# A change to a kernel

A Trainium2 kernel in raw Bass. Each change is traced through the code before it is run; then its result is given, and at the end why.

## The kernel

This version passes the check below. Parts that the changes do not touch are left out, as marked.

~~~python
import concourse.bass as bass
from concourse import mybir
from contextlib import ExitStack
import struct
SIZE = (8, 24)
FIRST = (0, 8)
G = max(SIZE)
MOVED = 8
def lora_prompt_pool_kernel(
    nc: bass.Bass,
    x_n: bass.AP,
    x_t: bass.AP,
    w_pack: bass.AP,
    a_nat: bass.AP,
    b_nat: bass.AP,
    b1: bass.AP,
    ids: bass.AP,
    kinds_g: bass.AP,
    out: bass.AP,
    sizes,
):
    fp32 = mybir.dt.float32
# ... lines 23 to 25 left out
    ALU = mybir.AluOpType
    ACT = mybir.ActivationFunctionType
    B, S, D, L, R, A = sizes
    P = 128
    NS = S // P
    ND = D // P
    NT = 3
    V = 4
    RING = 8
    NG = len(SIZE)
    NR = 16
    VY = 8
    REP = 3
    TL = (REP - 1) * R
    TH = REP * R
    K = TH + 2
    F0 = 64
    M = 128
    DZ = D + 2
    NEG = -1e30
    BIG = 1e38
    LOG2E = 1.4426950408889634
    ROUND = 12582912.0
# ... lines 49 to 51 left out
    NUDGE = 6e-5 / LN2
    R0 = 10
    LEAD = 4
    ON_POOL = [b for b in range(B) if b % 2 == 1 and (b < 16 or b in (19, 29, 31))]
    EARLY = (17, 19, 21, 23, 26, 29)
    SLOTS = [b % 2 if b < R0 else (b - R0) % 3 for b in range(B)]
    FREED_BY = [max([a for a in range(b) if SLOTS[a] == SLOTS[b]], default=None) for b in range(B)]
    MINUS_TWO = struct.unpack("<f", struct.pack("<I", 0xBF80BF80))[0]
    ONE_TWO = struct.unpack("<f", struct.pack("<I", 0x3F803F80))[0]
    NUDGE_TWO = struct.unpack("<f", struct.pack("<I", 0x38B538B5))[0]
    ctx = ExitStack()
    with ctx:
        def sb(name, shape, dt=fp32):
            return ctx.enter_context(nc.sbuf_tensor(name, shape, dt))
        def sem(name):
            return ctx.enter_context(nc.semaphore(name))
        x1 = sb("x1", [P, B, NS, DZ])
        xT = sb("xT", [P, RING, ND, S])
        tanh = sb("tanh", [2 * A, V, S])
        tT = sb("tT", [P, V, S], f32r)
        q = sb("q", [P, V, NS, S], f32r)
        yh = sb("yh", [P, VY, NS, DZ], f32r)
        yl = sb("yl", [P, VY, NS, DZ], f32r)
        o = sb("o", [P, V, NS, D])
        w_in = sb("w_in", [P, ND * L * R + ND * A + L * ND * R + ND * L + 1])
        a_in = sb("a_in", [L * R, D])
        b_in = o[0:K, 2:4, :, :].rearrange("p v c d -> p (v c d)")
        wall = sb("wall", [P, L, ND, M])
        wsel = sb("wsel", [P, V, ND, M])
        hB = sb("hB", [K, L * D], f32r)
        rB = o[0:K, 0:2, :, :].rearrange("p v c d -> p (v c d)")
        wallB = sb("wallB", [P, L, D], f32r)
# ... lines 84 to 87 left out
        ones = sb("ones", [P, P])
        spare = sb("spare", [P, 1])
        own = sb("own", [L * R, L])
        fold = sb("fold", [L * R, L, A])
        biasL = sb("biasL", [L + 1, M])
        hot = sb("hot", [L + 1, 2, B])
        bias = sb("bias", [P, B])
        ids_i = sb("ids_i", [L, 2, B], i32)
        ids_f = sb("ids_f", [L, 2, B])
        part = sb("part", [P, 1])
        low = sb("low", [F0, 1])
# ... lines 99 to 119 left out
        g_col = sb("g_col", [P, NG, NS, G])
        zc = sb("zc", [P, 2, NS])
        carry = sb("carry", [P, 2, NS * D])
        rz = sb("rz", [P, 2, NS])
        lB = w_in[:, 0:ND * L * R].rearrange("p (c k) -> p c k", c=ND)
        at = ND * L * R
        w1 = w_in[:, at:at + ND * A].rearrange("p (c a) -> p c a", c=ND)
        at += ND * A
        lAT = w_in[:, at:at + L * ND * R].rearrange("p (l c r) -> p l c r", l=L, c=ND)
        at += L * ND * R
        embT = w_in[:, at:at + ND * L].rearrange("p (c l) -> p c l", c=ND)
        at += ND * L
        v2 = w_in[:, at:at + 1]
        psum = ctx.enter_context(nc.psum_tensor("psum", [P, 8, 512], fp32))
        bank = [psum[:, i, :] for i in range(8)]
        proj_ps = [bank[2], bank[3], bank[0]]
        lora_ps = [bank[4], bank[5], bank[1]]
        score_ps = [bank[6], bank[7]]
        turn_ps = bank[6]
        arg_ps = [bank[0], bank[1]]
        pool_ps = [psum[:, 2 + 2 * k:4 + 2 * k, :] for k in range(3)]
        w_loaded = sem("w_loaded")
        a_loaded = sem("a_loaded")
        b_loaded = sem("b_loaded")
# ... lines 144 to 147 left out
        x_loaded = [sem(f"x_loaded{k}") for k in range(B // 2)]
        consts = sem("consts")
        ident_ready = sem("ident_ready")
        signs_ready = sem("signs_ready")
# ... lines 152 to 161 left out
        bias_mm = sem("bias_mm")
        bias_in = sem("bias_in")
        bias_ready = sem("bias_ready")
        counted = sem("counted")
        cnt_ready = sem("cnt_ready")
        tab_ready = sem("tab_ready")
        hB_ready = sem("hB_ready")
        rB_ready = sem("rB_ready")
        wallB_ready = sem("wallB_ready")
        tT_ones = sem("tT_ones")
        link_d = sem("link_d")
        w_selected = sem("w_selected")
        projected = sem("projected")
        th_ready = sem("th_ready")
        tanh_ready = sem("tanh_ready")
        t_ready = sem("t_ready")
        lora_done = sem("lora_done")
        scored = sem("scored")
        x1_ready = sem("x1_ready")
        carried = sem("carried")
# ... lines 182 to 191 left out
        g_ready = sem("g_ready")
# ... lines 193 to 197 left out
        yh_ready = sem("yh_ready")
        yl_ready = sem("yl_ready")
        pooled = sem("pooled")
# ... lines 201 to 205 left out
        def group(b):
            return 1 if b >= FIRST[1] else 0
        def local(b):
            return b - FIRST[group(b)]
        def on_pool(b):
            return b in ON_POOL
        def pool_adds(b):
            return len([a for a in ON_POOL if a < b])
        def wait_bank(eng, b):
            if on_pool(b):
                eng.wait_ge(carried, pool_adds(b) + 1)
            else:
                eng.wait_ge(x1_ready, b - pool_adds(b) + 1)
        def wait_x1(eng, b):
            if on_pool(b):
# ... lines 221 to 271 left out
        def _(pool):
# ... lines 273 to 312 left out
            def language(b):
                return pool.value_load(ids_i[0:1, 0, b:b + 1], min_val=0, max_val=L - 1)
            def select(b, lang):
                if b >= V:
                    pool.wait_ge(projected, b - V + 1)
                nc.gpsimd.tensor_copy(wsel[:, b % V, :, :], wall[:, bass.ds(lang, 1), :, :].rearrange("p a c n -> p (a c) n")
                                      ).then_inc(w_selected, 1)
            def n_parts(g):
                pool.wait_ge(n_whole, g + 1)
                of = slice(0, SIZE[g])
                nc.gpsimd.tensor_copy(n_part[of, g, 0, :], n_row[of, g, :]).then_inc(parts_link, 1)
                pool.wait_ge(parts_link, 2 * g + 1)
                nc.gpsimd.tensor_tensor(n_part[of, g, 1, :], n_row[of, g, :], n_part[of, g, 0, :], ALU.subtract).then_inc(n_ready, 1)
# ... lines 326 to 331 left out
            def mask_part(n):
                c, t = n // NT, n % NT
                compare, base, step = ((ALU.is_ge, -c * P, 1), (ALU.is_ge, c * P, -1), (ALU.not_equal, c * P, -1))[t]
                nc.gpsimd.affine_select(out=mask[:, t, c, :], in_=mask[:, t, c, :], compare_op=compare, fill=NEG,
                                        base=base, pattern=[[step, S]], channel_multiplier=-step).then_inc(mask_ready, 1)
            def add_lora(b):
                k = pool_adds(b)
                pool.wait_ge(carried, k + 1)
                pool.wait_ge(x_loaded[b // 2], 16)
                nc.gpsimd.tensor_tensor(x1[:, b, :, 0:D], carry[:, k % 2, :].rearrange("p (c d) -> p c d", c=NS), x1[:, b, :, 0:D],
                                        ALU.add).then_inc(x1_pool, 1)
            pool.wait_ge(ids_loaded, 16)
            first = language(0)
            pool.wait_ge(wall_ready, 3)
            for b in range(B):
                select(b, first if b == 0 else language(b))
                if b == 0:
                    nc.gpsimd.affine_select(out=identb[:], in_=ones[:], compare_op=ALU.is_equal, fill=0.0, base=0,
                                            pattern=[[-1, P]], channel_multiplier=1).then_inc(ident_ready, 1)
                if b == 1:
                    nc.gpsimd.memset(mask[:].rearrange("p t c n -> p (t c n)").bitcast(fp32), NUDGE_TWO).then_inc(mask_ready, 1)
                    pool.wait_ge(mask_ready, 1)
                if 2 <= b < 2 + NT * NS:
                    mask_part(b - 2)
                if b >= 8 and on_pool(b - 7):
                    add_lora(b - 7)
                if b == 18:
                    n_parts(0)
                if b == 20:
                    m_parts(0)
            add_lora(B - 3)
            n_parts(1)
# ... lines 364 to 366 left out
        def _(pe):
            def language(b):
                return pe.value_load(ids_i[0:1, 0, b:b + 1], min_val=0, max_val=L - 1)
            def kind_of(b):
                return pe.value_load(ids_i[0:1, 1, b:b + 1], min_val=0, max_val=NT - 1)
            def project(b):
                if b % 2 == 0:
                    pe.wait_ge(xT_loaded[b // 2 % (RING // 2)], 16 * (b // RING + 1))
                pe.wait_ge(w_selected, b + 1)
                if b >= 3:
                    pe.wait_ge(tanh_ready, b - 2)
                    pe.wait_ge(t_ready, b - 2)
                for c in range(ND):
                    last = nc.tensor.matmul(proj_ps[b % 3][:, 0:S], wsel[:, b % V, c, :], xT[:, b % RING, c, :],
                                            start=(c == 0), stop=(c == ND - 1))
                last.then_inc(projected, 1)
            def expand(b, lang):
                pe.wait_ge(t_ready, b + 1)
                if b >= 3:
                    wait_bank(pe, b - 3)
                for s in range(NS):
                    last = nc.tensor.matmul(lora_ps[b % 3][:, s * D:(s + 1) * D], tT[:, b % V, s * P:(s + 1) * P],
                                            wallB[:, bass.ds(lang, 1), :].rearrange("p a n -> p (a n)"), start=True, stop=True)
                last.then_inc(lora_done, 1)
            def score(b):
                pe.wait_ge(tanh_ready, b + 1)
                g, k = group(b), local(b) // 2
                if b == FIRST[1] + 1:
                    pe.wait_ge(cnt_ready, 1)
                nc.tensor.matmul(score_ps[g][:, 0:S], strip[:, G - 2 - 2 * k:G - 2 - 2 * k + P], tanh[:, b // 2 % V, :],
                                 start=(k == 0), stop=(k == SIZE[g] // 2 - 1)).then_inc(scored, 2)
            def keep_warm(n):
                for _ in range(n):
                    nc.tensor.matmul(bank[7][:, :], nc.const_aps.tensor(1.0, (P, P), bf16),
                                     nc.const_aps.tensor(1.0, (P, NS * S), bf16), start=True, stop=True)
# ... lines 402 to 407 left out
            def turn_g(g):
                pe.wait_ge(g_row_ready, g + 1)
                n = SIZE[g]
                for s in range(NS):
                    last = nc.tensor.transpose(turn_ps[:, s * n:(s + 1) * n], g_row[0:n, g, s * P:(s + 1) * P], ident[0:n, 0:n])
                last.then_inc(g_turned, 1)
            def argument(b, kind):
                if b % MOVED == 0:
                    pe.wait_ge(moved[b // MOVED], 64)
                if b == 0:
                    pe.wait_ge(mask_ready, 1 + NT * NS)
                    pe.wait_ge(ident_ready, 4)
                    pe.wait_ge(t_ready, B - 2)
                    pe.wait_ge(tanh_ready, B - 2)
                if b == 1:
                    wait_bank(pe, B - 3)
                if b >= 2:
                    pe.wait_ge(q_ready, b - 1)
                nc.tensor.matmul(arg_ps[b % 2][:, :], identb[:],
                                 mask[:, bass.ds(kind, 1), :, :].rearrange("p a c n -> p (a c n)"),
                                 start=True, stop=False)
                for s in range(NS):
                    last = nc.tensor.matmul(arg_ps[b % 2][:, s * S:(s + 1) * S], n_arg[:, b % NR, s * P:(s + 1) * P],
                                            m_arg[:, b % NR, :], start=False, stop=(s == NS - 1))
                last.then_inc(arg_ready, 1)
            def pool_rows(b):
                pe.wait_ge(q_ready, b + 1)
                pe.wait_ge(yl_ready, b + 1)
                if b == 0:
                    pe.wait_ge(tanh_ready, B)
                    pe.wait_ge(t_ready, B)
                if b == 1:
                    wait_bank(pe, B - 2)
                    wait_bank(pe, B - 1)
# ... lines 442 to 446 left out
                for j in range(NS):
                    for s in range(NS):
                        for k, part_y in enumerate((yh, yl)):
                            last = nc.tensor.matmul(pool_ps[SLOTS[b]][:, j, 0:DZ], q[:, b % V, s, j * P:(j + 1) * P],
                                                    part_y[:, b % VY, s, :], start=(s + k == 0), stop=(s + k == NS))
                last.then_inc(pooled, 1)
            keep_warm(7)
            pe.wait_ge(w_loaded, 16)
            for c in range(ND):
                last = nc.tensor.matmul(bank[0][0:L * R, 0:A], lB[:, c, :], w1[:, c, :], start=(c == 0), stop=(c == ND - 1))
            last.then_inc(G_done, 1)
            keep_warm(2)
            pe.wait_ge(a_loaded, 16)
            pe.wait_ge(G_ready, 1)
            for c in range(ND):
                nc.tensor.matmul(bank[2 + c][:, 0:L * A], a_in[:, c * P:(c + 1) * P],
                                 fold[:].rearrange("k l a -> k (l a)"), start=True, stop=True).then_inc(folded, 1)
            for c in range(ND):
                last = nc.tensor.matmul(bank[1][0:L, 0:A], embT[:, c, :], w1[:, c, :], start=(c == 0), stop=(c == ND - 1))
            last.then_inc(bias_mm, 1)
            keep_warm(2)
            pe.wait_ge(bias_in, 2)
            pe.wait_ge(b1_loaded, 16)
            nc.tensor.matmul(bank[1][:, 128:128 + B], biasL[:], hot[:, 0, :], start=True, stop=True).then_inc(bias_mm, 1)
            keep_warm(1)
            pe.wait_ge(strip_ready, 2)
            langs, kinds = [], []
            for b in range(B - 1):
                project(b)
                if B - 7 <= b < B - 4:
                    langs.append(language(b + 4))
                elif B - 4 <= b < B - 2:
                    kinds.append(kind_of(b - B + 4))
                if b == 2:
                    pe.wait_ge(wallB_ready, 1)
                    pe.wait_ge(tT_ones, 1)
                if b >= 2:
                    expand(b - 2, language(b - 2))
                if b == 4:
                    count()
                if b >= 3 and b % 2 == 1:
                    score(b - 2)
                if b == 15:
                    turn_g(0)
            project(B - 1)
            expand(B - 3, langs[0])
            score(B - 3)
            argument(0, kinds[0])
            expand(B - 2, langs[1])
            score(B - 1)
            expand(B - 1, langs[2])
            argument(1, kinds[1])
            for b in range(B):
                pool_rows(b)
# ... lines 501 to 503 left out
                    turn_g(1)
        @block.scalar
        def _(act):
            act.dma_start(a_in[:], a_nat).then_inc(a_loaded, 16)
            act.dma_start(b_in, b_nat).then_inc(b_loaded, 16)
            act.wait_ge(consts, 1)
            nc.scalar.activation(spare[:], ones[:, 0:1], ACT.Tanh)
            act.wait_ge(bias_in, 1)
            act.dma_start(biasL[L:L + 1, F0:F0 + A], b1).then_inc(b1_loaded, 16)
            act.dma_start(kindr_i[:], kinds_g).then_inc(kinds_loaded, 16)
            act.wait_ge(w_loaded, 16)
# ... lines 515 to 518 left out
            for h in range(2):
                nc.scalar.copy(strip[h * A:(h + 1) * A, G - 2 + h:G - 1 + h], v2[h * A:(h + 1) * A, :]).then_inc(strip_ready, 1)
            nc.scalar.activation(m_arg[:].rearrange("p g n -> p (g n)").bitcast(fp32), ones[:, 0:1].to_broadcast([P, NR * S // 2]),
                                 ACT.Copy, scale=0.0).then_inc(arg_zero, 1)
            act.wait_ge(b_loaded, 16)
            nc.scalar.copy(hB[:], b_in).then_inc(hB_ready, 1)
            act.wait_ge(bias_mm, 2)
            nc.scalar.copy(bias[:], bank[1][:, 128:128 + B]).then_inc(bias_ready, 1)
            act.wait_ge(bias_ready, 1)
            act.wait_ge(tT_ones, 1)
            act.wait_ge(tails_ready, 3)
            def high_t(b):
                act.wait_ge(projected, b + 1)
                if b >= V:
                    act.wait_ge(lora_done, b - V + 1)
                nc.scalar.copy(tT[0:TH, b % V, :], proj_ps[b % 3][0:TH, 0:S]).then_inc(th_ready, 1)
            def squash(b):
                if b >= 2 * V:
                    act.wait_ge(scored, b // 2 * 2 - 2 * V + 2)
                h = b % 2
                nc.scalar.activation(tanh[h * A:(h + 1) * A, b // 2 % V, :], proj_ps[b % 3][F0:F0 + A, 0:S], ACT.Tanh,
                                     bias=bias[F0:F0 + A, b:b + 1]).then_inc(tanh_ready, 1)
            def whole(g):
                act.wait_ge(scored, FIRST[g] + SIZE[g])
                of = slice(0, SIZE[g])
                nc.scalar.activation(n_row[of, g, :], score_ps[g][of, 0:S], ACT.Identity, bias=rounds[of, 0:1], scale=LOG2E
                                     ).then_inc(n_link, 1)
                act.wait_ge(n_link, g + 1)
                nc.scalar.activation(n_row[of, g, :], n_row[of, g, :], ACT.Identity, bias=rounds[of, 1:2]).then_inc(n_whole, 1)
            def grow(g):
                act.wait_ge(f_ready, g + 1)
                nc.scalar.activation(g_row[0:SIZE[g], g, :], f_row[0:SIZE[g], g, :], ACT.Exp).then_inc(g_row_ready, 1)
            def column(g):
                act.wait_ge(g_turned, g + 1)
                n = SIZE[g]
                nc.scalar.copy(g_col[:, g, :, 0:n], turn_ps[:, 0:NS * n].rearrange("p (c b) -> p c b", c=NS)).then_inc(g_ready, 1)
            def high_y(b):
                if b in FIRST:
                    act.wait_ge(g_ready, group(b) + 1)
                wait_x1(act, b)
                if b >= VY:
                    act.wait_ge(pooled, b - VY + 1)
                for s in range(NS):
                    last = nc.scalar.activation(yh[:, b % VY, s, :], x1[:, b, s, :], ACT.Copy,
                                                scale=g_col[:, group(b), s, local(b):local(b) + 1])
                last.then_inc(yh_ready, 1)
            def powers(b):
                act.wait_ge(arg_ready, b + 1)
                if b >= V:
                    act.wait_ge(pooled, b - V + 1)
                nc.scalar.activation(q[:, b % V, :, :].rearrange("p c n -> p (c n)"), arg_ps[b % 2][:], ACT.Exp, scale=LN2
                                     ).then_inc(q_ready, 1)
            def take(b):
                k = pool_adds(b)
                act.wait_ge(lora_done, b + 1)
                if k >= 2:
                    act.wait_ge(x1_pool, k - 1)
                nc.scalar.copy(carry[:, k % 2, :], lora_ps[b % 3][:]).then_inc(carried, 1)
            for b in range(B):
                high_t(b)
                squash(b)
                if b == 5:
                    act.wait_ge(counted, 1)
                    nc.scalar.copy(cnt[:].rearrange("p b c -> p c b"), bank[7][:, 0:NS * B].rearrange("p (c b) -> p c b", c=NS)
                                   ).then_inc(cnt_ready, 1)
                if b >= 3 and on_pool(b - 3) and b < B:
                    take(b - 3)
                if b == 10:
                    whole(0)
                if b == 14:
                    grow(0)
                if b == 16:
                    column(0)
                if b in EARLY:
                    high_y(EARLY.index(b))
            take(B - 3)
            powers(0)
            whole(1)
            take(B - 1)
            powers(1)
            for b in range(len(EARLY), FIRST[1]):
                high_y(b)
            for b in range(B):
                if b + 2 < B:
                    powers(b + 2)
# ... lines 604 to 610 left out
        def _(dve):
            linked = [0]
            def link(ins):
                linked[0] += 1
                ins.then_inc(link_d, 1)
                dve.wait_ge(link_d, linked[0])
            nc.vector.memset(biasL[:], 0.0).then_inc(bias_in, 1)
            link(nc.vector.memset(hot[:], 1.0))
            nc.vector.memset(pre[:, :, 0:1], -BIG)
            nc.vector.memset(suf[:, :, S:S + 1], -BIG)
            nc.vector.memset(tT[:].bitcast(fp32), 1.0).then_inc(tT_ones, 1)
            nc.vector.memset(wallB[:].bitcast(fp32), 0.0).then_inc(rB_ready, 1)
            dve.wait_ge(G_done, 1)
            dve.wait_ge(ident_ready, 3)
            nc.vector.tensor_tensor(fold[:], bank[0][0:L * R, 0:A].rearrange("p (l a) -> p l a", l=1).to_broadcast([L * R, L, A]),
                                    own[:].rearrange("p (l a) -> p l a", a=1).to_broadcast([L * R, L, A]), ALU.mult
                                    ).then_inc(G_ready, 1)
            dve.wait_ge(ids_loaded, 16)
            link(nc.vector.tensor_copy(ids_f[:], ids_i[:]))
            nc.vector.tensor_scalar(hot[0:L, :, :], ids_f[:], part[0:L, :], None, ALU.is_equal)
            for c in range(ND):
                dve.wait_ge(folded, c + 1)
                if c == 0:
                    dve.wait_ge(tails_ready, 1)
                nc.vector.tensor_tensor(wall[:, :, c, F0:F0 + A], bank[2 + c][:, 0:L * A].rearrange("p (l a) -> p l a", l=L),
                                        w1[:, c:c + 1, :].to_broadcast([P, L, A]), ALU.add).then_inc(wall_ready, 1)
            dve.wait_ge(bias_mm, 1)
            nc.vector.tensor_copy(biasL[0:L, F0:F0 + A], bank[1][0:L, 0:A]).then_inc(bias_in, 1)
            dve.wait_ge(b_loaded, 16)
            dve.wait_ge(signs_ready, 1)
            nc.vector.tensor_scalar(rB, b_in, low[0:K, :], None, ALU.mult).then_inc(rB_ready, 1)
            dve.wait_ge(hB_ready, 1)
            dve.wait_ge(rB_ready, 2)
            nc.vector.scalar_tensor_tensor(wallB[0:K, :, :].rearrange("p l d -> p (l d)"), hB[:].bitcast(fp32),
                                           sign[0:K, :], rB, ALU.mult, ALU.add).then_inc(wallB_ready, 1)
            def low_t(b):
                dve.wait_ge(th_ready, b + 1)
                nc.vector.tensor_tensor(tT[TL:TH, b % V, :], proj_ps[b % 3][TL:TH, 0:S], tT[TL:TH, b % V, :].bitcast(fp32),
                                        ALU.subtract).then_inc(t_ready, 1)
            def add_lora(b):
                dve.wait_ge(x_loaded[b // 2], 16)
                dve.wait_ge(lora_done, b + 1)
                nc.vector.tensor_tensor(x1[:, b, :, 0:D], lora_ps[b % 3][:].rearrange("p (c d) -> p c d", c=NS),
                                        x1[:, b, :, 0:D], ALU.add).then_inc(x1_ready, 1)
            def caps(n):
                if n == 0:
                    dve.wait_ge(kinds_loaded, 16)
                    dve.wait_ge(tails_ready, 3)
                    link(nc.vector.tensor_copy(kindr[:], kindr_i[:]))
                elif n == 1:
                    link(nc.vector.tensor_tensor(cap[:], kindr[:].rearrange("p (t g) -> p t g", t=1).to_broadcast([G, NT, NG]),
                                                 forbidden[:].rearrange("p (t g) -> p t g", g=1).to_broadcast([G, NT, NG]),
                                                 ALU.is_equal))
                else:
                    link(nc.vector.tensor_scalar(cap[:], cap[:], -2 * BIG, BIG, ALU.mult, ALU.add))
            def fraction(g, n):
                of = slice(0, SIZE[g])
                if n == 0:
                    dve.wait_ge(n_whole, g + 1)
                    nc.vector.scalar_tensor_tensor(f_row[of, g, :], n_row[of, g, :], -LN2_HI, score_ps[g][of, 0:S],
                                                   ALU.mult, ALU.add).then_inc(f_link, 1)
                else:
                    dve.wait_ge(f_link, g + 1)
                    nc.vector.scalar_tensor_tensor(f_row[of, g, :], n_row[of, g, :], -LN2_LO, f_row[of, g, :], ALU.mult, ALU.add
                                                   ).then_inc(f_ready, 1)
# ... lines 676 to 692 left out
            def low_y(b, s):
                if b >= B:
                    return
                if s == 0:
                    dve.wait_ge(yh_ready, b + 1)
                    if b >= VY:
                        dve.wait_ge(pooled, b - VY + 1)
                ins = nc.vector.scalar_tensor_tensor(yl[:, b % VY, s, :], x1[:, b, s, :],
                                                     g_col[:, group(b), s, local(b):local(b) + 1], yh[:, b % VY, s, :].bitcast(fp32),
                                                     ALU.mult, ALU.subtract)
                if s == NS - 1:
                    ins.then_inc(yl_ready, 1)
            def clear(n):
                if n < 4:
                    nc.vector.memset(n_arg[:, n * (NR // 4):(n + 1) * (NR // 4), :].rearrange("p g n -> p (g n)").bitcast(fp32),
                                     MINUS_TWO).then_inc(arg_clear, 1)
                else:
                    part_of = ((0, 5), (5, 10), (10, NR))[n - 4]
                    dve.wait_ge(arg_zero, 1)
                    nc.vector.memset(m_arg[0:2, part_of[0]:part_of[1], :].rearrange("p g n -> p (g n)").bitcast(fp32), ONE_TWO
                                     ).then_inc(arg_clear, 1)
            dve.wait_ge(tT_ones, 1)
            for b in range(B):
                low_t(b)
                if b < 7:
                    clear(b)
                if 7 <= b < 10:
                    caps(b - 7)
                if b in (12, 13):
                    fraction(0, b - 12)
                if 14 <= b < 18:
                    maximum(0, b - 14)
                if b - 2 in EARLY:
                    for s in range(NS):
                        low_y(EARLY.index(b - 2), s)
                if b >= 2 and not on_pool(b - 2):
                    add_lora(b - 2)
            add_lora(B - 2)
            def divide(b, k):
                dve.wait_ge(r_ready, k)
                if b >= V:
# ... lines 734 to 768 left out
            for b in range(R0):
# ... lines 770 to 777 left out
                elif b == 2:
                    maximum(1, 2)
                    maximum(1, 3)
                    for s in range(NS):
                        low_y(len(EARLY), s)
                elif b == 3:
                    for s in range(NS):
                        low_y(len(EARLY) + 1, s)
            for b in range(R0, B - 2, 2):
                k += 1
                output_pair(b, k)
# ... lines 789 to 791 left out
_NAMES = ['x', 'itok_B_0_2', 'itok_B_0_3', 'L0_cond_lora_A', 'L0_cond_lora_B', 'L0_cond_lang_embed',
          'L1_cond_W1', 'L1_cond_b1', 'L1_cond_v']
def laid_out(inputs, np):
    x, kind, lang, lA, lB, emb, w1, b1, v = (np.asarray(inputs[n]) for n in _NAMES)
    B, S, D = x.shape
    L, R, _ = lA.shape
    A = w1.shape[1]
    P = 128
    ND = D // P
    arrays = {
        "x_n": x.reshape(B, S // P, P, D).transpose(2, 0, 1, 3),
        "x_t": x.reshape(B, S, ND, P).transpose(3, 0, 2, 1),
        "w_pack": np.concatenate([
            lB.reshape(L, ND, P, R).transpose(2, 1, 0, 3).reshape(P, -1),
            w1.reshape(ND, P, A).transpose(1, 0, 2).reshape(P, -1),
            lA.reshape(L, R, ND, P).transpose(3, 0, 2, 1).reshape(P, -1),
            emb.reshape(L, ND, P).transpose(2, 1, 0).reshape(P, -1),
            np.concatenate([v, v]).reshape(P, 1),
        ], axis=1),
        "a_nat": lA.reshape(L * R, D),
# ... lines 812 to 818 left out
def kernel(**inputs):
# ... lines 820 to 825 left out
    B, S, D = sizes[:3]
    args = [nc.dram_tensor(f"in_{k}", a.shape, _mybir.dt.from_np(a.dtype), kind="ExternalInput").ap() for k, a in arrays.items()]
    out = nc.dram_tensor("out", (128, B, S // 128, D), _mybir.dt.float32, kind="ExternalOutput").ap()
# ... lines 829 to 833 left out
~~~

## The check

Each version is built for the chip and then run in the instruction-level simulator with its race detector on. The run must end, and the outputs must be finite and agree with the reference within bounds. A version can fail by a data race, a semaphore race, a deadlock, NaN or inf, wrong values, a read of memory that it has not written, or a refusal by the build. The simulator fills memory that was never written with NaN and refuses most reads of bytes that still belong to an earlier tile.

## Change 1, to the kernel above

~~~diff
--- before.py
+++ after.py
@@ -52,8 +52,9 @@
     NUDGE = 6e-5 / LN2
     R0 = 10
     LEAD = 4
-    ON_POOL = [b for b in range(B) if b % 2 == 1 and (b < 16 or b in (19, 29, 31))]
-    EARLY = (17, 19, 21, 23, 26, 29)
+    NP = B // 2
+    EARLY_STEP = 8
+    ON_POOL = (9, 11, 13, 15, 29, 31)
     SLOTS = [b % 2 if b < R0 else (b - R0) % 3 for b in range(B)]
     FREED_BY = [max([a for a in range(b) if SLOTS[a] == SLOTS[b]], default=None) for b in range(B)]
     MINUS_TWO = struct.unpack("<f", struct.pack("<I", 0xBF80BF80))[0]
@@ -74,7 +75,7 @@
         yl = sb("yl", [P, VY, NS, DZ], f32r)
         o = sb("o", [P, V, NS, D])
         w_in = sb("w_in", [P, ND * L * R + ND * A + L * ND * R + ND * L + 1])
-        a_in = sb("a_in", [L * R, D])
+        a_in = sb("a_in", [P, D])
         b_in = o[0:K, 2:4, :, :].rearrange("p v c d -> p (v c d)")
         wall = sb("wall", [P, L, ND, M])
         wsel = sb("wsel", [P, V, ND, M])
@@ -88,9 +89,9 @@
         ones = sb("ones", [P, P])
         spare = sb("spare", [P, 1])
         own = sb("own", [L * R, L])
-        fold = sb("fold", [L * R, L, A])
-        biasL = sb("biasL", [L + 1, M])
-        hot = sb("hot", [L + 1, 2, B])
+        fold = sb("fold", [P, L, A])
+        biasL = sb("biasL", [P, M])
+        hot = sb("hot", [P, 2, B])
         bias = sb("bias", [P, B])
         ids_i = sb("ids_i", [L, 2, B], i32)
         ids_f = sb("ids_f", [L, 2, B])
@@ -121,19 +122,19 @@
         zc = sb("zc", [P, 2, NS])
         carry = sb("carry", [P, 2, NS * D])
         rz = sb("rz", [P, 2, NS])
-        lB = w_in[:, 0:ND * L * R].rearrange("p (c k) -> p c k", c=ND)
-        at = ND * L * R
-        w1 = w_in[:, at:at + ND * A].rearrange("p (c a) -> p c a", c=ND)
-        at += ND * A
+        WC = L + L * R + A
+        chunk = w_in[:, 0:ND * WC].rearrange("p (c k) -> p c k", c=ND)
+        embT = chunk[:, :, 0:P]
+        lB = chunk[:, :, L:L + P]
+        w1 = chunk[:, :, L + L * R:WC]
+        at = ND * WC
         lAT = w_in[:, at:at + L * ND * R].rearrange("p (l c r) -> p l c r", l=L, c=ND)
         at += L * ND * R
-        embT = w_in[:, at:at + ND * L].rearrange("p (c l) -> p c l", c=ND)
-        at += ND * L
         v2 = w_in[:, at:at + 1]
         psum = ctx.enter_context(nc.psum_tensor("psum", [P, 8, 512], fp32))
         bank = [psum[:, i, :] for i in range(8)]
-        proj_ps = [bank[2], bank[3], bank[0]]
-        lora_ps = [bank[4], bank[5], bank[1]]
+        proj_ps = [bank[2], bank[3]]
+        lora_ps = [psum[:, 0:2, :], psum[:, 4:6, :]]
         score_ps = [bank[6], bank[7]]
         turn_ps = bank[6]
         arg_ps = [bank[0], bank[1]]
@@ -166,6 +167,8 @@
         cnt_ready = sem("cnt_ready")
         tab_ready = sem("tab_ready")
         hB_ready = sem("hB_ready")
+        pads_ready = sem("pads_ready")
+        wallB_clear = sem("wallB_clear")
         rB_ready = sem("rB_ready")
         wallB_ready = sem("wallB_ready")
         tT_ones = sem("tT_ones")
@@ -211,6 +214,8 @@
             return b in ON_POOL
         def pool_adds(b):
             return len([a for a in ON_POOL if a < b])
+        def lora_of(b):
+            return lora_ps[b // 2 % 2][:, b % 2, :]
         def wait_bank(eng, b):
             if on_pool(b):
                 eng.wait_ge(carried, pool_adds(b) + 1)
@@ -341,23 +346,22 @@
                 nc.gpsimd.tensor_tensor(x1[:, b, :, 0:D], carry[:, k % 2, :].rearrange("p (c d) -> p c d", c=NS), x1[:, b, :, 0:D],
                                         ALU.add).then_inc(x1_pool, 1)
             pool.wait_ge(ids_loaded, 16)
-            first = language(0)
+            first = [language(b) for b in range(V)]
             pool.wait_ge(wall_ready, 3)
             for b in range(B):
-                select(b, first if b == 0 else language(b))
-                if b == 0:
+                select(b, first[b] if b < V else language(b))
+                if b == 3:
                     nc.gpsimd.affine_select(out=identb[:], in_=ones[:], compare_op=ALU.is_equal, fill=0.0, base=0,
                                             pattern=[[-1, P]], channel_multiplier=1).then_inc(ident_ready, 1)
-                if b == 1:
                     nc.gpsimd.memset(mask[:].rearrange("p t c n -> p (t c n)").bitcast(fp32), NUDGE_TWO).then_inc(mask_ready, 1)
                     pool.wait_ge(mask_ready, 1)
-                if 2 <= b < 2 + NT * NS:
-                    mask_part(b - 2)
+                if 4 <= b < 4 + NT * NS:
+                    mask_part(b - 4)
                 if b >= 8 and on_pool(b - 7):
                     add_lora(b - 7)
-                if b == 18:
+                if b == 16:
                     n_parts(0)
-                if b == 20:
+                if b == 21:
                     m_parts(0)
             add_lora(B - 3)
             n_parts(1)
@@ -373,25 +377,25 @@
                 if b % 2 == 0:
                     pe.wait_ge(xT_loaded[b // 2 % (RING // 2)], 16 * (b // RING + 1))
                 pe.wait_ge(w_selected, b + 1)
-                if b >= 3:
+                if b >= 4 and b % 2 == 0:
                     pe.wait_ge(tanh_ready, b - 2)
-                    pe.wait_ge(t_ready, b - 2)
+                    pe.wait_ge(t_ready, b // 2 - 1)
                 for c in range(ND):
-                    last = nc.tensor.matmul(proj_ps[b % 3][:, 0:S], wsel[:, b % V, c, :], xT[:, b % RING, c, :],
+                    last = nc.tensor.matmul(proj_ps[b // 2 % 2][:, b % 2 * S:(b % 2 + 1) * S], wsel[:, b % V, c, :], xT[:, b % RING, c, :],
                                             start=(c == 0), stop=(c == ND - 1))
                 last.then_inc(projected, 1)
             def expand(b, lang):
-                pe.wait_ge(t_ready, b + 1)
-                if b >= 3:
-                    wait_bank(pe, b - 3)
+                pe.wait_ge(t_ready, b // 2 + 1)
+                if b >= 4:
+                    wait_bank(pe, b - 4)
                 for s in range(NS):
-                    last = nc.tensor.matmul(lora_ps[b % 3][:, s * D:(s + 1) * D], tT[:, b % V, s * P:(s + 1) * P],
+                    last = nc.tensor.matmul(lora_of(b)[:, s * D:(s + 1) * D], tT[:, b % V, s * P:(s + 1) * P],
                                             wallB[:, bass.ds(lang, 1), :].rearrange("p a n -> p (a n)"), start=True, stop=True)
                 last.then_inc(lora_done, 1)
             def score(b):
-                pe.wait_ge(tanh_ready, b + 1)
+                pe.wait_ge(tanh_ready, b + 2)
                 g, k = group(b), local(b) // 2
-                if b == FIRST[1] + 1:
+                if b == FIRST[1]:
                     pe.wait_ge(cnt_ready, 1)
                 nc.tensor.matmul(score_ps[g][:, 0:S], strip[:, G - 2 - 2 * k:G - 2 - 2 * k + P], tanh[:, b // 2 % V, :],
                                  start=(k == 0), stop=(k == SIZE[g] // 2 - 1)).then_inc(scored, 2)
@@ -417,10 +421,8 @@
                 if b == 0:
                     pe.wait_ge(mask_ready, 1 + NT * NS)
                     pe.wait_ge(ident_ready, 4)
-                    pe.wait_ge(t_ready, B - 2)
-                    pe.wait_ge(tanh_ready, B - 2)
-                if b == 1:
-                    wait_bank(pe, B - 3)
+                if b < 2:
+                    wait_bank(pe, B - 4 + b)
                 if b >= 2:
                     pe.wait_ge(q_ready, b - 1)
                 nc.tensor.matmul(arg_ps[b % 2][:, :], identb[:],
@@ -435,7 +437,7 @@
                 pe.wait_ge(yl_ready, b + 1)
                 if b == 0:
                     pe.wait_ge(tanh_ready, B)
-                    pe.wait_ge(t_ready, B)
+                    pe.wait_ge(t_ready, NP)
                 if b == 1:
                     wait_bank(pe, B - 2)
                     wait_bank(pe, B - 1)
@@ -450,51 +452,48 @@
                             last = nc.tensor.matmul(pool_ps[SLOTS[b]][:, j, 0:DZ], q[:, b % V, s, j * P:(j + 1) * P],
                                                     part_y[:, b % VY, s, :], start=(s + k == 0), stop=(s + k == NS))
                 last.then_inc(pooled, 1)
-            keep_warm(7)
+            keep_warm(6)
             pe.wait_ge(w_loaded, 16)
             for c in range(ND):
-                last = nc.tensor.matmul(bank[0][0:L * R, 0:A], lB[:, c, :], w1[:, c, :], start=(c == 0), stop=(c == ND - 1))
+                last = nc.tensor.matmul(bank[0][:, 0:A], lB[:, c, :], w1[:, c, :], start=(c == 0), stop=(c == ND - 1))
             last.then_inc(G_done, 1)
-            keep_warm(2)
+            for c in range(ND):
+                last = nc.tensor.matmul(bank[1][:, 0:A], embT[:, c, :], w1[:, c, :], start=(c == 0), stop=(c == ND - 1))
+            last.then_inc(bias_mm, 1)
             pe.wait_ge(a_loaded, 16)
+            pe.wait_ge(pads_ready, 2)
             pe.wait_ge(G_ready, 1)
             for c in range(ND):
                 nc.tensor.matmul(bank[2 + c][:, 0:L * A], a_in[:, c * P:(c + 1) * P],
                                  fold[:].rearrange("k l a -> k (l a)"), start=True, stop=True).then_inc(folded, 1)
-            for c in range(ND):
-                last = nc.tensor.matmul(bank[1][0:L, 0:A], embT[:, c, :], w1[:, c, :], start=(c == 0), stop=(c == ND - 1))
-            last.then_inc(bias_mm, 1)
-            keep_warm(2)
             pe.wait_ge(bias_in, 2)
             pe.wait_ge(b1_loaded, 16)
             nc.tensor.matmul(bank[1][:, 128:128 + B], biasL[:], hot[:, 0, :], start=True, stop=True).then_inc(bias_mm, 1)
             keep_warm(1)
             pe.wait_ge(strip_ready, 2)
             langs, kinds = [], []
-            for b in range(B - 1):
-                project(b)
-                if B - 7 <= b < B - 4:
-                    langs.append(language(b + 4))
-                elif B - 4 <= b < B - 2:
-                    kinds.append(kind_of(b - B + 4))
-                if b == 2:
+            for p in range(NP):
+                project(2 * p)
+                project(2 * p + 1)
+                if NP - 3 <= p < NP - 1:
+                    langs += [language(2 * p + 2), language(2 * p + 3)]
+                elif p == NP - 1:
+                    kinds += [kind_of(0), kind_of(1)]
+                if p == 1:
                     pe.wait_ge(wallB_ready, 1)
                     pe.wait_ge(tT_ones, 1)
-                if b >= 2:
-                    expand(b - 2, language(b - 2))
-                if b == 4:
+                if p >= 1:
+                    for b in (2 * p - 2, 2 * p - 1):
+                        expand(b, langs[b - B + 4] if b >= B - 4 else language(b))
+                    score(2 * p - 2)
+                if p == 2:
                     count()
-                if b >= 3 and b % 2 == 1:
-                    score(b - 2)
-                if b == 15:
+                if p == 7:
                     turn_g(0)
-            project(B - 1)
-            expand(B - 3, langs[0])
-            score(B - 3)
+            expand(B - 2, langs[2])
+            expand(B - 1, langs[3])
+            score(B - 2)
             argument(0, kinds[0])
-            expand(B - 2, langs[1])
-            score(B - 1)
-            expand(B - 1, langs[2])
             argument(1, kinds[1])
             for b in range(B):
                 pool_rows(b)
@@ -504,7 +503,7 @@
                     turn_g(1)
         @block.scalar
         def _(act):
-            act.dma_start(a_in[:], a_nat).then_inc(a_loaded, 16)
+            act.dma_start(a_in[0:L * R, :], a_nat).then_inc(a_loaded, 16)
             act.dma_start(b_in, b_nat).then_inc(b_loaded, 16)
             act.wait_ge(consts, 1)
             nc.scalar.activation(spare[:], ones[:, 0:1], ACT.Tanh)
@@ -522,22 +521,26 @@
                                  ACT.Copy, scale=0.0).then_inc(arg_zero, 1)
             act.wait_ge(b_loaded, 16)
             nc.scalar.copy(hB[:], b_in).then_inc(hB_ready, 1)
+            act.wait_ge(signs_ready, 1)
+            nc.scalar.activation(rB, b_in, ACT.Copy, scale=low[0:K, :]).then_inc(rB_ready, 1)
             act.wait_ge(bias_mm, 2)
             nc.scalar.copy(bias[:], bank[1][:, 128:128 + B]).then_inc(bias_ready, 1)
             act.wait_ge(bias_ready, 1)
             act.wait_ge(tT_ones, 1)
             act.wait_ge(tails_ready, 3)
-            def high_t(b):
+            def high_t(p):
+                act.wait_ge(projected, 2 * p + 2)
+                if p >= 2:
+                    act.wait_ge(lora_done, 2 * p - 2)
+                nc.scalar.copy(tT[0:TH, 2 * (p % 2):2 * (p % 2) + 2, :].rearrange("k b n -> k (b n)"), proj_ps[p % 2][0:TH, :]
+                               ).then_inc(th_ready, 1)
+            def squash(b):
                 act.wait_ge(projected, b + 1)
-                if b >= V:
-                    act.wait_ge(lora_done, b - V + 1)
-                nc.scalar.copy(tT[0:TH, b % V, :], proj_ps[b % 3][0:TH, 0:S]).then_inc(th_ready, 1)
-            def squash(b):
                 if b >= 2 * V:
                     act.wait_ge(scored, b // 2 * 2 - 2 * V + 2)
                 h = b % 2
-                nc.scalar.activation(tanh[h * A:(h + 1) * A, b // 2 % V, :], proj_ps[b % 3][F0:F0 + A, 0:S], ACT.Tanh,
-                                     bias=bias[F0:F0 + A, b:b + 1]).then_inc(tanh_ready, 1)
+                nc.scalar.activation(tanh[h * A:(h + 1) * A, b // 2 % V, :], proj_ps[b // 2 % 2][F0:F0 + A, h * S:(h + 1) * S],
+                                     ACT.Tanh, bias=bias[F0:F0 + A, b:b + 1]).then_inc(tanh_ready, 1)
             def whole(g):
                 act.wait_ge(scored, FIRST[g] + SIZE[g])
                 of = slice(0, SIZE[g])
@@ -552,16 +555,18 @@
                 act.wait_ge(g_turned, g + 1)
                 n = SIZE[g]
                 nc.scalar.copy(g_col[:, g, :, 0:n], turn_ps[:, 0:NS * n].rearrange("p (c b) -> p c b", c=NS)).then_inc(g_ready, 1)
-            def high_y(b):
-                if b in FIRST:
-                    act.wait_ge(g_ready, group(b) + 1)
-                wait_x1(act, b)
-                if b >= VY:
-                    act.wait_ge(pooled, b - VY + 1)
-                for s in range(NS):
-                    last = nc.scalar.activation(yh[:, b % VY, s, :], x1[:, b, s, :], ACT.Copy,
-                                                scale=g_col[:, group(b), s, local(b):local(b) + 1])
-                last.then_inc(yh_ready, 1)
+            def high_y(b, halves=range(NS)):
+                if 0 in halves:
+                    if b in FIRST:
+                        act.wait_ge(g_ready, group(b) + 1)
+                    wait_x1(act, b)
+                    if b >= VY:
+                        act.wait_ge(pooled, b - VY + 1)
+                for s in halves:
+                    ins = nc.scalar.activation(yh[:, b % VY, s, :], x1[:, b, s, :], ACT.Copy,
+                                               scale=g_col[:, group(b), s, local(b):local(b) + 1])
+                    if s == NS - 1:
+                        ins.then_inc(yh_ready, 1)
             def powers(b):
                 act.wait_ge(arg_ready, b + 1)
                 if b >= V:
@@ -573,31 +578,31 @@
                 act.wait_ge(lora_done, b + 1)
                 if k >= 2:
                     act.wait_ge(x1_pool, k - 1)
-                nc.scalar.copy(carry[:, k % 2, :], lora_ps[b % 3][:]).then_inc(carried, 1)
-            for b in range(B):
-                high_t(b)
-                squash(b)
-                if b == 5:
+                nc.scalar.copy(carry[:, k % 2, :], lora_of(b)).then_inc(carried, 1)
+            for p in range(NP):
+                if p == 5:
+                    whole(0)
+                if p == EARLY_STEP:
+                    column(0)
+                squash(2 * p)
+                if p >= EARLY_STEP:
+                    high_y(p - EARLY_STEP, (0,))
+                high_t(p)
+                squash(2 * p + 1)
+                if p >= EARLY_STEP:
+                    high_y(p - EARLY_STEP, (1,))
+                if p >= 1 and on_pool(2 * p - 1):
+                    take(2 * p - 1)
+                if p == 3:
                     act.wait_ge(counted, 1)
                     nc.scalar.copy(cnt[:].rearrange("p b c -> p c b"), bank[7][:, 0:NS * B].rearrange("p (c b) -> p c b", c=NS)
                                    ).then_inc(cnt_ready, 1)
-                if b >= 3 and on_pool(b - 3) and b < B:
-                    take(b - 3)
-                if b == 10:
-                    whole(0)
-                if b == 14:
+                if p == 6:
                     grow(0)
-                if b == 16:
-                    column(0)
-                if b in EARLY:
-                    high_y(EARLY.index(b))
-            take(B - 3)
             powers(0)
+            powers(1)
             whole(1)
             take(B - 1)
-            powers(1)
-            for b in range(len(EARLY), FIRST[1]):
-                high_y(b)
             for b in range(B):
                 if b + 2 < B:
                     powers(b + 2)
@@ -616,42 +621,49 @@
                 dve.wait_ge(link_d, linked[0])
             nc.vector.memset(biasL[:], 0.0).then_inc(bias_in, 1)
             link(nc.vector.memset(hot[:], 1.0))
+            nc.vector.memset(a_in[L * R:P, :], 0.0).then_inc(pads_ready, 1)
+            nc.vector.memset(fold[L * R:P, :, :], 0.0).then_inc(pads_ready, 1)
             nc.vector.memset(pre[:, :, 0:1], -BIG)
             nc.vector.memset(suf[:, :, S:S + 1], -BIG)
             nc.vector.memset(tT[:].bitcast(fp32), 1.0).then_inc(tT_ones, 1)
-            nc.vector.memset(wallB[:].bitcast(fp32), 0.0).then_inc(rB_ready, 1)
+            nc.vector.memset(wallB[:].bitcast(fp32), 0.0).then_inc(wallB_clear, 1)
             dve.wait_ge(G_done, 1)
             dve.wait_ge(ident_ready, 3)
-            nc.vector.tensor_tensor(fold[:], bank[0][0:L * R, 0:A].rearrange("p (l a) -> p l a", l=1).to_broadcast([L * R, L, A]),
+            nc.vector.tensor_tensor(fold[0:L * R, :, :], bank[0][0:L * R, 0:A].rearrange("p (l a) -> p l a", l=1).to_broadcast([L * R, L, A]),
                                     own[:].rearrange("p (l a) -> p l a", a=1).to_broadcast([L * R, L, A]), ALU.mult
                                     ).then_inc(G_ready, 1)
             dve.wait_ge(ids_loaded, 16)
             link(nc.vector.tensor_copy(ids_f[:], ids_i[:]))
             nc.vector.tensor_scalar(hot[0:L, :, :], ids_f[:], part[0:L, :], None, ALU.is_equal)
+            dve.wait_ge(bias_mm, 1)
+            nc.vector.tensor_copy(biasL[0:L, F0:F0 + A], bank[1][0:L, 0:A]).then_inc(bias_in, 1)
             for c in range(ND):
                 dve.wait_ge(folded, c + 1)
                 if c == 0:
                     dve.wait_ge(tails_ready, 1)
                 nc.vector.tensor_tensor(wall[:, :, c, F0:F0 + A], bank[2 + c][:, 0:L * A].rearrange("p (l a) -> p l a", l=L),
                                         w1[:, c:c + 1, :].to_broadcast([P, L, A]), ALU.add).then_inc(wall_ready, 1)
-            dve.wait_ge(bias_mm, 1)
-            nc.vector.tensor_copy(biasL[0:L, F0:F0 + A], bank[1][0:L, 0:A]).then_inc(bias_in, 1)
-            dve.wait_ge(b_loaded, 16)
             dve.wait_ge(signs_ready, 1)
-            nc.vector.tensor_scalar(rB, b_in, low[0:K, :], None, ALU.mult).then_inc(rB_ready, 1)
             dve.wait_ge(hB_ready, 1)
-            dve.wait_ge(rB_ready, 2)
+            dve.wait_ge(rB_ready, 1)
+            dve.wait_ge(wallB_clear, 1)
             nc.vector.scalar_tensor_tensor(wallB[0:K, :, :].rearrange("p l d -> p (l d)"), hB[:].bitcast(fp32),
                                            sign[0:K, :], rB, ALU.mult, ALU.add).then_inc(wallB_ready, 1)
-            def low_t(b):
-                dve.wait_ge(th_ready, b + 1)
-                nc.vector.tensor_tensor(tT[TL:TH, b % V, :], proj_ps[b % 3][TL:TH, 0:S], tT[TL:TH, b % V, :].bitcast(fp32),
-                                        ALU.subtract).then_inc(t_ready, 1)
-            def add_lora(b):
-                dve.wait_ge(x_loaded[b // 2], 16)
-                dve.wait_ge(lora_done, b + 1)
-                nc.vector.tensor_tensor(x1[:, b, :, 0:D], lora_ps[b % 3][:].rearrange("p (c d) -> p c d", c=NS),
-                                        x1[:, b, :, 0:D], ALU.add).then_inc(x1_ready, 1)
+            def low_t(p):
+                dve.wait_ge(th_ready, p + 1)
+                pair = tT[TL:TH, 2 * (p % 2):2 * (p % 2) + 2, :].rearrange("k b n -> k (b n)")
+                nc.vector.tensor_tensor(pair, proj_ps[p % 2][TL:TH, :], pair.bitcast(fp32), ALU.subtract).then_inc(t_ready, 1)
+            def add_lora(p):
+                b = 2 * p
+                dve.wait_ge(x_loaded[p], 16)
+                if on_pool(b + 1):
+                    dve.wait_ge(lora_done, b + 1)
+                    nc.vector.tensor_tensor(x1[:, b, :, 0:D], lora_of(b).rearrange("p (c d) -> p c d", c=NS),
+                                            x1[:, b, :, 0:D], ALU.add).then_inc(x1_ready, 1)
+                else:
+                    dve.wait_ge(lora_done, b + 2)
+                    nc.vector.tensor_tensor(x1[:, b:b + 2, :, 0:D], lora_ps[p % 2].rearrange("p b (c d) -> p b c d", c=NS),
+                                            x1[:, b:b + 2, :, 0:D], ALU.add).then_inc(x1_ready, 2)
             def caps(n):
                 if n == 0:
                     dve.wait_ge(kinds_loaded, 16)
@@ -712,22 +724,26 @@
                     nc.vector.memset(m_arg[0:2, part_of[0]:part_of[1], :].rearrange("p g n -> p (g n)").bitcast(fp32), ONE_TWO
                                      ).then_inc(arg_clear, 1)
             dve.wait_ge(tT_ones, 1)
-            for b in range(B):
-                low_t(b)
-                if b < 7:
-                    clear(b)
-                if 7 <= b < 10:
-                    caps(b - 7)
-                if b in (12, 13):
-                    fraction(0, b - 12)
-                if 14 <= b < 18:
-                    maximum(0, b - 14)
-                if b - 2 in EARLY:
+            for p in range(NP):
+                low_t(p)
+                if p >= 1:
+                    add_lora(p - 1)
+                if p < 7:
+                    clear(p)
+                if 2 <= p < 5:
+                    caps(p - 2)
+                if p == 5:
+                    fraction(0, 0)
+                    fraction(0, 1)
+                if 6 <= p < 8:
+                    maximum(0, 2 * p - 12)
+                    maximum(0, 2 * p - 11)
+                if p > EARLY_STEP:
                     for s in range(NS):
-                        low_y(EARLY.index(b - 2), s)
-                if b >= 2 and not on_pool(b - 2):
-                    add_lora(b - 2)
-            add_lora(B - 2)
+                        low_y(p - EARLY_STEP - 1, s)
+            add_lora(NP - 1)
+            for s in range(NS):
+                low_y(FIRST[1] - 1, s)
             def divide(b, k):
                 dve.wait_ge(r_ready, k)
                 if b >= V:
@@ -778,11 +794,6 @@
                 elif b == 2:
                     maximum(1, 2)
                     maximum(1, 3)
-                    for s in range(NS):
-                        low_y(len(EARLY), s)
-                elif b == 3:
-                    for s in range(NS):
-                        low_y(len(EARLY) + 1, s)
             for b in range(R0, B - 2, 2):
                 k += 1
                 output_pair(b, k)
@@ -802,10 +813,12 @@
         "x_n": x.reshape(B, S // P, P, D).transpose(2, 0, 1, 3),
         "x_t": x.reshape(B, S, ND, P).transpose(3, 0, 2, 1),
         "w_pack": np.concatenate([
-            lB.reshape(L, ND, P, R).transpose(2, 1, 0, 3).reshape(P, -1),
-            w1.reshape(ND, P, A).transpose(1, 0, 2).reshape(P, -1),
+            np.concatenate([
+                emb.reshape(L, ND, P).transpose(2, 1, 0),
+                lB.reshape(L, ND, P, R).transpose(2, 1, 0, 3).reshape(P, ND, L * R),
+                w1.reshape(ND, P, A).transpose(1, 0, 2),
+            ], axis=2).reshape(P, -1),
             lA.reshape(L, R, ND, P).transpose(3, 0, 2, 1).reshape(P, -1),
-            emb.reshape(L, ND, P).transpose(2, 1, 0).reshape(P, -1),
             np.concatenate([v, v]).reshape(P, 1),
         ], axis=1),
         "a_nat": lA.reshape(L * R, D),
~~~

### Trace

1. Hunks in order.
 - Constants: `NP = B // 2`, `EARLY_STEP = 8`, and a shorter `ON_POOL`, all odd.
 - Buffers: `a_in`, `fold`, `biasL` and `hot` grow to P partitions. `w_in` is repacked as `chunk`, with `embT` and `lB` as P-wide views.
 - PSUM: `proj_ps` becomes banks 2 and 3, a pair of batches in each. `lora_ps` becomes banks 0-1 and 4-5, reached by `lora_of`.
 - Semaphores: `pads_ready` and `wallB_clear` are new; `t_ready` and `th_ready` now count pairs.
 - Pool: four first loads, mask parts at b=4 onward, `n_parts(0)` at 16, `m_parts(0)` at 21.
 - PE: `project`, `expand`, `score`, `argument`, the prologue and the pair loop.
 - ACT: `a_in` DMA, `rB`, `high_t(p)`, `squash`, split `high_y`, `take`, loop.
 - DVE: pad memsets, earlier bias copy, pair `low_t` and `add_lora`, loop.
 - Host: `w_pack` order.

2. Sizes. `v` twice gives P rows, so A=64. The pair view `proj_ps[p % 2][0:TH, :]` of 512 columns matches 2*S, so S=256; SIZE sums to 32, so B=32 and NP=16. L and R are not printed. The host concatenates emb, lB, w1 per chunk, the order of the views at 0, L and L+L*R. The P-wide views stay inside a chunk if L*R+A >= 128. The extra output rows are computed from loaded weights, and DVE reads only 0:L or 0:L*R.

3. Are the padded operands written? `a_in[L * R:P]` and `fold[L * R:P]` are memset, each adding 1 to `pads_ready`, and PE waits for 2, `a_loaded` and `G_ready`. `biasL` is all zero except row L (DMA) and 0:L (copy). `hot` is all 1.0 first, so its extra rows meet zeros. All are covered. Legality of start partition L*R cannot be computed without L and R.

4. Prologue order. PE issues G, then `bias_mm` 1 without needing DVE. DVE writes `fold`, then the bias copy gives `bias_in` 2, then the `wall` adds. PE waits `G_ready`, produces `folded`, then waits `bias_in` 2. No cycle. Bank 1's second matmul follows the DVE copy through `bias_in`.

5. `rB` on ACT: it waits `b_loaded` and `signs_ready`. DVE waits `hB_ready` 1, `rB_ready` 1, `wallB_clear` 1. Each semaphore has one increment, so no wait is met by another one. The removed DVE `b_loaded` wait is carried by `hB_ready`, and DVE no longer reads `b_in`.

6. `tT` slots. `high_t(2)` overwrites slots 0 and 1, used by batches 0 and 1, and waits `lora_done` 2. At p=15 it waits 28, covering batches 26 and 27. `low_t(p)` waits `th_ready` p+1. Both close.

7. Reuse of the projection banks. `project(4)` writes bank 2 after `tanh_ready` 2 and `t_ready` 1, covering both tanh reads and, through `low_t(0)`, `high_t(0)`. `project(30)` waits 28 and 14, which is pair 13. Reuse across pairs is ordered.

8. Within a pair: does anything read the bank while its second half is written? PE issues `project(2 * p)` and then `project(2 * p + 1)`. The second has the waits `w_selected` b+1 and, for odd b, nothing about ACT. It writes `proj_ps[b // 2 % 2][:, S:2S]`, all 128 partitions. On ACT, `squash(2 * p)` now comes before `high_t(p)`, and its only wait on `projected` is `act.wait_ge(projected, b + 1)`. At p=0 that is 1, reached when `project(0)` ends. It then reads `proj_ps[0][64:128, 0:256]`, bank 2, quadrants 2 and 3. Meanwhile `project(1)` writes bank 2, columns 256:512, quadrants 0 to 3.

9. Could other waits keep those apart? The `bias_ready` and `tails_ready` waits happen once, before the loop, and say nothing about `project(1)`. `w_selected` 2 comes from Pool, whose first four selects need no `projected`. For p=7, `squash(14)` waits `projected` 15 and `scored` 8; `project(15)` waits only `w_selected` 16, and `select(15)` waits `projected` 12. At p=15 the same holds for 30 and 31. So for every p no edge joins the ACT read and the PE write. The bytes are disjoint and the first group has stopped, so values are safe in a byte-only view. The Trainium skill's page "PSUM — Partial Sum Buffer" states that a TensorE write and a ScalarE access to one bank and quadrant collide even at disjoint columns. This suspicion does not close.

10. Did the earlier version have this? There each batch had a whole bank, and `squash(b)` followed `high_t(b)`; reuse waited for `tanh_ready` and `t_ready`. The ACT/DVE overlap of `squash` and `low_t` is partitions 64:128 against TL:TH, which end by 64 and lie in other quadrants. So this exposure is new.

11. Lora banks. Batch b and b-4 share a bank; `expand(b)` calls `wait_bank(pe, b - 4)`. Pair adds raise `x1_ready` by 2, a Pool pair by 1 with the other through `carried`. For b=12 the wait concerns 8, count 9, reached by the single add of pair 4. Ordered. Initial uses of banks 0 and 1 follow `G_ready`, `bias_in`, and `t_ready`, which lies behind ACT's bias copy.

12. Deadlock. ACT `take(13)` at p=7 needs `x1_pool` 1, from Pool at b=16, after `select(16)` with `projected` 13, available at PE p=6. `take(15)` needs 2 from b=18, which needs `projected` 15 at p=7. `whole(0)` at p=5 needs `scored` 8 from PE p=4, which needs `tanh_ready` 8 from ACT p=3. `turn_g(0)` at p=7 follows `grow(0)` at p=6. No cycle in printed lines.

13. Tail. `argument(0)` and `argument(1)` write banks 0 and 1, last held by batches 28 and 29, with `wait_bank` on each. `pool_rows(0)` waits `tanh_ready` 32 and `t_ready` 16; `pool_rows(1)` waits batches 30 and 31. `high_y` covers 0..7 at p=8..15, `low_y` 0..6 plus 7 after. Ordered. `count`, `maximum`, `divide`, `output`, `move`, `m_parts` and `wait_x1` are partly unseen and carry no verdict.

14. Weighing. Slots, counts and startup look sound. The one open place is bank 2 or 3 being written by `project(2p+1)` while `squash(2p)` reads the same bank and quadrants, first at p=0 with no ordering edge. The forecast is a PSUM bank conflict, with doubt left because the bytes do not overlap.

Verdict before the run: it fails with a data race (chance of passing: 36 in 100).

### Result

The version failed with a data race.

~~~text
PsumBankConflict: PSUM bank conflict (core 0): Activation READ(psum) and the earlier PE WRITE(psum) both use PSUM bank 2, partitions 64-95, and nothing orders them: the earlier instruction is PE instruction #18 and engine Activation is only synchronized with PE instructions through #16.
Prior Instruction I-869 :  PE Matmult out=[dt.float32@psum_set+1280:[[4096, 128], [1, 256]]] in=[dt.float32@xT_set+768:[[4096, 128], [1, 256]], dt.float32@wsel_set+384:[[1024, 128], [1, 128]]] start_tensor_calc=False stop_tensor_calc=True tile_size=(128, 128) tile_position=(0, 0)  update:S[projected]++1
Current Instruction I-2647 : ACT Activation wait:S[projected]>=1 out=[dt.float32@tanh_set:[[1024, 64], [1, 256]]] in=[dt.float32@psum_set+263168:[[4096, 64], [1, 256]], dt.float32@bias_set+2048:[[32, 64], [1, 1]], 1, 0] func=ActivationFunctionType.Tanh  update:S[tanh_ready]++1
~~~

## Trying a fix

Steps 8 and 9 found it. I-2647 is `squash(0)` with `projected` >= 1; I-869 is the last matmul of `project(1)`, columns 256:512 of bank 2. PE #18 is that matmul; the wait covers only #16. The even `squash` must wait for the pair's count.

~~~diff
--- before.py
+++ after.py
@@ -536,5 +536,5 @@
                                ).then_inc(th_ready, 1)
             def squash(b):
-                act.wait_ge(projected, b + 1)
+                act.wait_ge(projected, b // 2 * 2 + 2)
                 if b >= 2 * V:
                     act.wait_ge(scored, b // 2 * 2 - 2 * V + 2)
~~~

Both squashes of pair p now wait for `projected` 2p+2, so neither reads while that pair's bank is written; bank reuse already waits for `tanh_ready` and `t_ready`. `project(2p+1)` needs select(2p+1), which needs only `projected` 2p-2, so no cycle appears, and `high_t(p)` already waited for the same count. The remaining risk is a second fault hidden by this early stop, in the lora banks, the tail or the left-out lines. Chance of passing: 80 in 100.

The patched version passed the check.

The pass confirms that the wait for the whole pair orders the read; the patched version was not run on a chip. The patch cures the fault and gives up only the overlap of `squash(2 * p)` and the first half of `high_y` with `project(2p+1)`. "needs only `projected` 2p-2" holds for the wait in `select`; Pool reaches a later `select` past other waits too, such as `carried` in `add_lora` and `n_whole` in `n_parts(0)`.

## Why change 1 failed

The deciding rule is in the message and in the Trainium skill's page "PSUM — Partial Sum Buffer": a TensorE write and a ScalarE read need ordering per bank and quadrant, even at disjoint columns. Before the change each batch in flight had a whole projection bank, so a wait for its own `projected` count was enough.

On a chip. The page reports `PSUM_COLLISION` and wrong read data where two such accesses overlap in time. This kernel was not run on a chip.

The trace in hindsight. Steps 8 and 9 decided it: they named bank 2, `squash(0)` against `project(1)`, and the missing edge. The doubt in step 14, "because the bytes do not overlap", is settled: the checker objects by bank and partitions. Step 3 left the legality of start partition L*R open; the patched version keeps those memsets, so the check accepts them. Step 12 spoke for printed lines only; with `count` and `maximum` partly left out, the pass shows no deadlock in the patched version.

To carry over. When two batches are packed into one PSUM bank, check that each ACT or DVE access to one half is ordered, before or after, against the matmuls that write the other half in the same quadrants, because ordering is needed by bank and quadrant and not by columns. Here the read waits for the second half's matmuls; holding those matmuls back until the read is done would order the two as well.
